# A change to a kernel

A Trainium2 kernel in raw Bass. Each change is traced through the code before it is run; then its result is given, and at the end why.

## The inputs

From the reference program:

~~~python
kernel_name = 'mk_vit_tower_d1_tok_img1024_r4_a1b711'
~~~

The reference program's inputs, by name, type and shape:

~~~text
x: float32 [16, 512, 256, 4]
L0_tok_weight: float32 [256, 4]
L0_tok_weighted_sum: float32 [256, 256]
L0_attn_wq: float32 [256, 1024]
L0_attn_wk: float32 [256, 1024]
L0_attn_wv: float32 [256, 1024]
L0_attn_wo: float32 [1024, 256]
L0_attn_proj: float32 [64, 64]
L0_attn_w1: float32 [256, 1024]
L0_attn_b1: float32 [1024]
L0_attn_w2: float32 [1024, 256]
L0_attn_b2: float32 [256]
L0_attn_g1: float32 [256]
L0_attn_beta1: float32 [256]
L0_attn_g2: float32 [256]
L0_attn_beta2: float32 [256]
L0_ffn_gate_w: float32 [9, 256]
L0_ffn_dyn_gate_w: float32 [8, 128, 256]
L0_ffn_dyn_up_w: float32 [8, 128, 256]
L0_ffn_dyn_down_w: float32 [8, 256, 128]
L0_ffn_sh_gate_w: float32 [1, 512, 256]
L0_ffn_sh_up_w: float32 [1, 512, 256]
L0_ffn_sh_down_w: float32 [1, 256, 512]
~~~

## The kernel

This version passes the check below. Parts that the changes do not touch are left out, as marked.

~~~python
import math
from contextlib import ExitStack
import concourse.bass as bass
from concourse import mybir
F32 = mybir.dt.float32
F16 = mybir.dt.float16
U32 = mybir.dt.uint32
ALU = mybir.AluOpType
ACT = mybir.ActivationFunctionType
AX = mybir.AxisListType
P = 128
T = 512
SEQS = 16
D = 256
DT = D // P
XK = 8
HEADS = 16
DH = 64
QT = HEADS * DH // P
VW = DH + 1
CH = 4
# ... lines 22 to 35 left out
TOK_SCALE = 256.0
V_SCALE = 64.0
WO_SCALE = 64.0
PHI_DOWN = 16.0
QK_SCALE = 1 / PHI_DOWN
def count(i, per, k):
    return i * per + k
def units(u, per, k):
    return count(u[0], 2 * per, u[1] * per + k)
def after(u, n):
# ... lines 46 to 48 left out
def exp_ln_tables(nc, act):
    act.add_instruction(mybir.InstLoadActFuncSet(name=nc.get_next_instruction_name(), act_func_set_id=EXP_LN_SET))
# ... lines 51 to 60 left out
def attention_phase(nc, io, w1_w, w2_w, mlp_loaded):
    with ExitStack() as ctx:
        def sb(name, shape, dt=F32):
            return ctx.enter_context(nc.sbuf_tensor(name, [P, *shape], dt))
        def sem(name):
            return ctx.enter_context(nc.semaphore(name))
# ... lines 67 to 77 left out
        with ExitStack() as pre:
            def tmp(name, shape, dt=F32):
                return pre.enter_context(nc.sbuf_tensor(name, [P, *shape], dt))
# ... lines 81 to 96 left out
            qk_hi = pre.enter_context(nc.semaphore("qk_hi"))
# ... lines 98 to 102 left out
            with nc.Block() as block:
# ... lines 104 to 136 left out
                def _(act):
                    act.dma_start(wqkT[:, 0:QT, :], io["wqT"].rearrange("(t p) n -> p t n", p=P)).then_inc(proj_loaded, 16)
                    act.dma_start(wqkT[:, QT:2 * QT, :], io["wkT"].rearrange("(t p) n -> p t n", p=P)).then_inc(proj_loaded, 16)
                    for k in range(XK):
# ... lines 141 to 143 left out
                        nc.scalar.activation(qk_h[:, k % DT, qk_cols(k)], ps[k % 2][:, :], ACT.Copy,
                                             scale=QK_SCALE).then_inc(qk_hi, 1)
# ... lines 146 to 197 left out
        def bank(name, dt=F32):
            return ctx.enter_context(nc.psum_tensor(name, [P, 2048 // (4 if dt == F32 else 2)], dt))
# ... lines 200 to 363 left out
        def _(sp):
# ... lines 365 to 370 left out
            def rows(name, u):
                return io[name][u[0], :, :, u[1] * HALF:(u[1] + 1) * HALF].rearrange("t p n -> p t n")
# ... lines 373 to 381 left out
            def clear_slots(e):
                rows = io["slot_dram"][e * SLOTS:(e + 1) * SLOTS, :].rearrange("(p n) w -> p n w", p=P)
# ... lines 384 to 422 left out
        def _(pe):
# ... lines 424 to 427 left out
            def half(u):
# ... lines 429 to 487 left out
            def scores(i, c, q):
# ... lines 489 to 493 left out
                for k, h in enumerate(quad_heads(q)):
                    rows = slice(DH * (h % 2), DH * (h % 2) + DH)
# ... lines 496 to 565 left out
        def _(act):
            exp_ln_tables(nc, act)
            def split(u, k):
                act.wait_ge(x_loaded[k], units(u, 16, 16))
                if some(units(u, XS, k + 1 - XS)):
                    act.wait_ge(tok_done, units(u, XS, k + 1 - XS))
                nc.scalar.activation(xh[:, k, :, :], xs[:, k, :, :], ACT.Copy).then_inc(xh_ready, 1)
            def h(u):
# ... lines 574 to 577 left out
                nc.scalar.activation(hT[:, :, :], pM[:, :].rearrange("p (m n) -> p m n", m=DT), ACT.Copy,
                                     scale=1 / TOK_SCALE).then_inc(h_ready, 1)
# ... lines 580 to 602 left out
            def features(w, n, bank_no, before):
# ... lines 604 to 607 left out
                nc.scalar.activation(rz[:, s, :, :], pF[bank_no][:, :].rearrange("p (b n) -> p b n", b=2), ACT.Relu,
                                     scale=-PHI_DOWN).then_inc(z_read, 1)
# ... lines 610 to 614 left out
            def values(w, n, bank_no, before):
                c, eight = 2 * w[1] + n // 2, n % 2
                act.wait_ge(v_done, units(w, VALS, n + 1))
                nc.scalar.activation(vh[:, c, 8 * eight:8 * eight + 8, 0:DH],
                                     pF[bank_no][:, :].rearrange("p (h e) -> p h e", e=DH), ACT.Copy,
                                     scale=1 / V_SCALE).then_inc(vh_ready, 1)
# ... lines 621 to 657 left out
        def _(ve):
# ... lines 659 to 748 left out
            def sums(i, c, g):
# ... lines 750 to 753 left out
                if c == 0:
# ... lines 755 to 759 left out
                    for b in range(2):
                        rows = slice(b * DH, (b + 1) * DH)
                        nc.vector.tensor_copy(kvacc[rows, pairs, b, :], found[rows, :, b, :]).then_inc(kva_ready, 1)
                else:
# ... lines 764 to 766 left out
                    for b in range(2):
                        rows = slice(b * DH, (b + 1) * DH)
# ... lines 769 to 773 left out
        def _(gp):
# ... lines 775 to 777 left out
            def split(u, k):
                gp.wait_ge(xh_ready, units(u, XS, k + 1))
                if some(units(u, XS, k + 1 - XS)):
                    gp.wait_ge(tok_done, units(u, XS, k + 1 - XS))
                nc.gpsimd.tensor_tensor(xl[:, k, :, :], xs[:, k, :, :], xh[:, k, :, :], ALU.subtract).then_inc(xl_ready, 1)
# ... lines 783 to 788 left out
            def scores_split(i, c, q):
                if q % 2 == 0:
                    gp.wait_ge(sh_ready, count(i, 16, 4 * c + q + 1))
                    nc.gpsimd.tensor_tensor(sl[:, q, :, :], sm[:, 0, :, :], sh[:, q, :, :],
                                            ALU.subtract).then_inc(sl_ready[0], 1)
            def outputs_split(i, c, g):
                n = 4 * c + g
                gp.wait_ge(oh_ready, count(i, 16, n + 1))
                nc.gpsimd.tensor_tensor(ol[:, n % 2, :], on[:, n % 2, :, :].rearrange("p a b -> p (a b)"),
                                        oh[:, n % 2, :], ALU.subtract).then_inc(ol_ready, 1)
            def sums_split(i, c, g):
# ... lines 800 to 802 left out
                nc.gpsimd.tensor_tensor(kvl[:, pairs, :, :], kvacc[:, pairs, :, :], kvh[:, pairs, :, :],
                                        ALU.subtract).then_inc(kvl_ready, 1)
            run(gp, dict(split=split, phi=phi, scores_split=scores_split, outputs_split=outputs_split,
                         sums_split=sums_split))
FT = 8
EXPERTS = 8
SLOTS = 1280
TILES = SLOTS // P
TOP = 4
ST = 4
TOKENS = SEQS * T
DUMMIES = P
W1_SCALE = 64.0
W2_SCALE = 64.0
# ... lines 817 to 828 stand in the diff
        def sem(name):
            return ctx.enter_context(nc.semaphore(name))
        w1_h, w1_l = sb("w1_h", [DT, FT * P], F16), sb("w1_l", [DT, FT * P], F16)
        w2_h, w2_l = sb("w2_h", [FT, D], F16), sb("w2_l", [FT, D], F16)
        sg_h, sg_l = sb("sg_h", [DT, 2 * ST * P], F16), sb("sg_l", [DT, 2 * ST * P], F16)
        sd_h, sd_l = sb("sd_h", [ST, D], F16), sb("sd_l", [ST, D], F16)
        gw_h, gw_l = sb("gw_h", [DT, EXPERTS + 1], F16), sb("gw_l", [DT, EXPERTS + 1], F16)
# ... lines 836 to 846 left out
        carry = sb("carry", [EXPERTS])
# ... lines 848 to 856 left out
        with ExitStack() as pre:
            def tmp(name, shape, dt=F32):
                return pre.enter_context(nc.sbuf_tensor(name, [P, *shape], dt))
# ... lines 860 to 924 left out
        gz = sb("gz", [4, T])
        gh, gl = sb("gh", [FT, T], F16), sb("gl", [FT, T], F16)
# ... lines 927 to 940 left out
        rw, m0, rank = sb("rw", [CH, EXPERTS]), sb("m0", [CH, EXPERTS]), sb("rank", [CH, EXPERTS])
        m16 = sb("m16", [CH, EXPERTS], F16)
# ... lines 943 to 945 left out
        def bank(name):
            return ctx.enter_context(nc.psum_tensor(name, [P, 512], F32))
        pW = [bank("pW0"), bank("pW1")]
# ... lines 949 to 954 stand in the diff
             "var2_done", "rs2_step", "tn2_ready", "n2h_ready", "n2l_ready")]
        (w1_done, gz_ready, gh_ready, gl_even, gl_odd, hx_added, w2_done, ht_ready, st3_ready, mv3_ready,
         rs3_step, xn_ready, xnh_ready, xnl_ready) = [sem(n) for n in (
             "w1_done", "gz_ready", "gh_ready", "gl_even", "gl_odd", "hx_added", "w2_done", "ht_ready", "st3_ready",
             "mv3_ready", "rs3_step", "xn_ready", "xnh_ready", "xnl_ready")]
        (lg_done, lg_ready, xt_done, xf_ready, gu_done, sz_ready, az_ready, ah_ready,
         al_ready, down_done, ob_ready, ob_stored) = [sem(n) for n in (
             "lg_done", "lg_ready", "xt_done", "xf_ready", "gu_done", "sz_ready",
             "az_ready", "ah_ready", "al_ready", "down_done", "ob_ready", "ob_stored")]
        (route, route_exp, mask_ready, cum_done, cum_read, routed, rows_sent, pads_zeroed) = [sem(n) for n in (
            "route", "route_exp", "mask_ready", "cum_done", "cum_read", "routed", "rows_sent", "pads_zeroed")]
        passed = sem("passed2")
        def run(engine, s):
            def body(i, before, after):
# ... lines 969 to 986 left out
                if before:
                    s["gate_up"](i - 1, after, (0,))
                if after:
                    s["shift2"](i + 1)
                if before:
                    s["gate_up"](i - 1, after, (1,))
                s["norm3"](i)
# ... lines 994 to 1010 stand in the diff
            s["scale2"](0)
            s["shift2"](0)
# ... lines 1013 to 1015 left out
                body(i, True, True)
            body(SEQS - 2, True, True)
# ... lines 1018 to 1023 stand in the diff
            return type(i) is int and i == 0
        block = ctx.enter_context(nc.Block())
        @block.sync
        def _(sp):
# ... lines 1028 to 1031 left out
            def store_out(i):
                rows = io["out"][0:TOKENS, :].rearrange("(s c p) n -> s p c n", c=CH, p=P)
                sp.wait_ge(ob_ready, count(i, CH, CH))
                sp.dma_start(rows[i], ob[:, :, :]).then_inc(ob_stored, 16)
            load(1)
            load(2)
            load(3)
            store_out(0)
            for i in range(2, SEQS - 2):
# ... lines 1041 to 1046 stand in the diff
        @block.tensor
        def _(pe):
            def three(out, wh, wl, mh, ml, first, last):
                pe.matmul(out, wh, mh, start=first, stop=False, skip_group_check=True)
                pe.matmul(out, wl, mh, start=False, stop=False, skip_group_check=True)
# ... lines 1052 to 1065 stand in the diff
                mm.then_inc(var2_done, 1)
            def w1(i, before, js):
                if js[0] == 0:
                    pe.wait_ge(n2h_ready, count(i, DT, DT))
                    pe.wait_ge(n2l_ready, count(i, DT, DT))
                for j in js:
                    if j >= 2:
                        pe.wait_ge(gz_ready, count(i, FT, j - 1))
                    elif not (type(i) is int and i < 2):
                        pe.wait_ge(az_ready, count(i, ST, -ST))
# ... lines 1076 to 1080 left out
            def w2(i, js):
# ... lines 1082 to 1094 left out
                for j in js:
                    pe.wait_ge(gh_ready, count(i, FT, j + 1))
                    pe.wait_ge(gl_odd if j % 2 else gl_even, count(i, FT // 2, j // 2 + 1))
# ... lines 1098 to 1101 left out
                if js[-1] == FT - 1:
                    mm.then_inc(w2_done, 1)
            def gate_up(i, after, js):
                if js[0] == 0:
                    pe.wait_ge(xf_ready, count(i, 2, 2))
                for j in js:
                    g, u = (pW[0], pW[1]) if j % 2 == 0 else (pA[0], pA[1])
                    if j >= 2:
                        pe.wait_ge(az_ready, count(i, ST, j - 1))
                    elif j == 0 and after is not None:
                        pe.wait_ge(gz_ready, count(i + 1, FT, FT))
                    elif j == 0:
                        pe.wait_ge(gz_ready, FT * SEQS)
                    elif after:
# ... lines 1116 to 1122 stand in the diff
                            mm = three(out[:, :], sg_h[:, t, cols], sg_l[:, t, cols], xnh[:, t, :], xnl[:, t, :],
                                       t == 0, t == DT - 1)
                        mm.then_inc(gu_done, 1)
            def down(i, ks):
                pe.wait_ge(ht_ready, 2 * SEQS if i == SEQS - 1 else count(i + 1, 2, 2))
                for k in ks:
                    pe.wait_ge(ah_ready, count(i, ST, k + 1))
                    pe.wait_ge(al_ready, count(i, ST, k + 1))
                    for c in range(CH):
                        toks = slice(c * P, (c + 1) * P)
                        mm = three(pY[c % 2][:, c // 2 * D:(c // 2 + 1) * D], ah[:, k, toks], al[:, k, toks],
                                   sd_h[:, k, :], sd_l[:, k, :], k == 0 and c < 2, k == ST - 1)
                if ks[-1] == ST - 1:
                    mm.then_inc(down_done, 1)
            def logits(i):
# ... lines 1138 to 1143 stand in the diff
                    for t in range(DT):
# ... lines 1145 to 1159 stand in the diff
                            w = (part * DT + t) * 2 + c
                            words = slice((part * DT + t) * P // 2, (part * DT + t + 1) * P // 2)
                            mm = pe.transpose(bank16[:, w * P:(w + 1) * P],
                                              xt[:, i % XT, 2 * half + c, words].bitcast(F16), ident16[:, :])
# ... lines 1164 to 1173 stand in the diff
                        first = False
                    if c < CH:
                        mm = pe.matmul(out, upto16[:, :], m16[:, c, :], start=first, stop=True, skip_group_check=True)
                        first = False
                mm.then_inc(cum_done, 1)
            def nothing(i, *rest):
                pass
# ... lines 1181 to 1190 stand in the diff
                for m in range(DT):
# ... lines 1192 to 1204 stand in the diff
                    act.wait_ge(tn2_ready, count(i, DT, 0))
                nc.scalar.activation(rs2[:, :], ln2[:, :], ACT.Exp, scale=-0.5).then_inc(rs2_step, 1)
            def shift2(i):
                for m in range(DT):
                    act.wait_ge(tn2_ready, count(i, DT, m + 1))
                    if not at_start(i):
                        act.wait_ge(w1_done, count(i, FT, 0))
                    nc.scalar.activation(n2h[:, m, :], tn2[:, m, :], ACT.Identity,
                                         bias=vecs[:, 1, m:m + 1]).then_inc(n2h_ready, 1)
            def w1(i, before, js):
                for j in js:
                    act.wait_ge(w1_done, count(i, FT, j + 1))
                    if j >= 4 or not at_start(i):
# ... lines 1218 to 1223 stand in the diff
                    act.wait_ge(ob_ready, count(i, CH, -CH))
                for b in range(2):
# ... lines 1226 to 1231 stand in the diff
                if i > 0:
                    act.wait_ge(xn_ready, count(i, CH, 0))
                nc.scalar.activation(rs3[:, :], ln3[:, :], ACT.Exp, scale=-0.5).then_inc(rs3_step, 1)
            def norm3(i):
# ... lines 1236 to 1238 left out
                for half in range(2):
                    act.wait_ge(xn_ready, count(i, CH, 2 * half + 2))
                    nc.scalar.activation(xt[:, i % XT, 2 * half:2 * half + 2, 0:D // 2].bitcast(F16),
                                         xn[:, 2 * half:2 * half + 2, :], ACT.Copy).then_inc(xnh_ready, 1)
            def gate_up(i, after, js):
                for j in js:
                    g = pW[0] if j % 2 == 0 else pA[0]
                    act.wait_ge(gu_done, count(i, 2 * ST, 2 * j + 1))
                    if j >= 2 or not at_start(i):
                        act.wait_ge(az_ready, count(i, ST, j - 1))
                    nc.scalar.activation(sz[:, j % 2, :], g[:, :], ACT.Silu, scale=1 / SH_SCALE).then_inc(sz_ready, 1)
            def logits(i):
                act.wait_ge(lg_done, count(i, 1, 1))
                if not at_start(i):
# ... lines 1253 to 1278 stand in the diff
            def centre2(i):
                ve.wait_ge(mean2_done, count(i, 1, 1))
                if not at_start(i):
                    ve.wait_ge(tn2_ready, count(i, DT, 0))
                for m in range(DT):
                    nc.vector.tensor_tensor(xc2[:, m, :], x1[:, m, :], pA[0][:, :], ALU.subtract).then_inc(xc2_ready, 1)
            def scale2(i):
                ve.wait_ge(rs2_step, count(i, 2, 2))
                ve.wait_ge(xc2_ready, count(i, DT, DT))
# ... lines 1288 to 1290 left out
                for m in range(DT):
                    nc.vector.scalar_tensor_tensor(tn2[:, m, :], xc2[:, m, :], vecs[:, 0, m:m + 1], rs2[:, :],
                                                   ALU.mult, ALU.mult).then_inc(tn2_ready, 1)
            def shift2(i):
                for m in range(DT):
                    ve.wait_ge(tn2_ready, count(i, DT, m + 1))
                    ve.wait_ge(n2h_ready, count(i, DT, m + 1))
                    nc.vector.scalar_tensor_tensor(n2l[:, m, :], tn2[:, m, :], vecs[:, 1, m:m + 1], n2h[:, m, :],
                                                   ALU.add, ALU.subtract).then_inc(n2l_ready, 1)
            def w1(i, before, js):
# ... lines 1301 to 1313 stand in the diff
                    ve.wait_ge(xn_ready, count(i, CH, 0))
                for b in range(2):
                    ve.wait_ge(ht_ready, count(i, 2, b + 1))
# ... lines 1317 to 1321 left out
            def norm3(i):
# ... lines 1323 to 1327 left out
                for c in range(CH):
                    nc.vector.tensor_scalar(xn[:, c, :], ht[:, i % 2, c, :], mv3[:, c, 0:1], rs3[:, c:c + 1],
                                            ALU.subtract, ALU.mult).then_inc(xn_ready, 1)
            def gate_up(i, after, js):
                for j in js:
                    u = pW[1] if j % 2 == 0 else pA[1]
                    ve.wait_ge(gu_done, count(i, 2 * ST, 2 * j + 2))
                    ve.wait_ge(sz_ready, count(i, ST, j + 1))
                    if j >= 2 or not at_start(i):
                        ve.wait_ge(al_ready, count(i, ST, j - 1))
                    nc.vector.scalar_tensor_tensor(az[:, j % 2, :], u[:, :], 1 / SH_SCALE, sz[:, j % 2, :],
                                                   ALU.mult, ALU.mult).then_inc(az_ready, 1)
                    ve.wait_ge(az_ready, count(i, ST, j + 1))
# ... lines 1341 to 1348 stand in the diff
                ve.wait_ge(routed, count(i, 1, 1))
                ve.wait_ge(ht_ready, count(i, 2, 2))
                if not at_start(i):
                    ve.wait_ge(ob_stored, count(i, 16, 0))
                ve.wait_ge(down_done, count(i, 1, 1))
                for c in range(CH):
                    nc.vector.scalar_tensor_tensor(ob[:, c, :], pY[c % 2][:, c // 2 * D:(c // 2 + 1) * D], w8[:, c:c + 1],
                                                   ht[:, i % 2, c, :],
                                                   ALU.mult, ALU.add).then_inc(ob_ready, 1)
            def flat(t):
                return t[:, :, :].rearrange("p c e -> p (c e)")
            def routing(i, lo, hi):
                E = EXPERTS
                state = [0]
                def link(make):
                    state[0] += 1
                    if lo < state[0] <= hi:
                        make().then_inc(route, 1)
                        ve.wait_ge(route, count(i, ROUTE_STEPS, state[0]))
# ... lines 1368 to 1380 left out
                lead, ex, cprev, su, mu, mf, t1, t2, gd = few
# ... lines 1382 to 1408 left out
                link(lambda: V.scalar_tensor_tensor(t2[:, :, :], rank[:, :, :], TOP - 0.5, t2[:, :, :],
                                                    ALU.is_lt, ALU.mult))
                link(lambda: V.tensor_tensor(rw[:, :, :], mu[:, :, :], t2[:, :, :], ALU.mult))
                link(lambda: V.tensor_reduce(s1[:, :], rw[:, :, :], AX.X, ALU.add))
                link(lambda: V.reciprocal(r1_[:, :], s1[:, :]))
                link(lambda: V.tensor_tensor(rw[:, :, :], rw[:, :, :], per_chunk(r1_), ALU.mult))
                link(lambda: V.tensor_scalar(m0[:, :, :], rw[:, :, :], 0.0, None, ALU.is_gt))
                assert state[0] == MASK_AFTER
# ... lines 1417 to 1425 stand in the diff
                    ve.wait_ge(cum_read, count(i, 1, 1))
                link(lambda: V.tensor_scalar(t2[:, :, :], mf[:, :, :], 1.0, 1e30, ALU.subtract, ALU.mult))
                link(lambda: V.tensor_tensor(ml9[:, :, 0:E], lg[:, :, 0:E], mf[:, :, :], ALU.mult))
                link(lambda: V.tensor_tensor(ml9[:, :, 0:E], ml9[:, :, 0:E], t2[:, :, :], ALU.add))
                link(lambda: V.tensor_copy(ml9[:, :, E], lg[:, :, E]))
                link(lambda: V.tensor_reduce(mx[:, :], ml9[:, :, :], AX.X, ALU.max))
                link(lambda: V.tensor_tensor(ml9[:, :, :], ml9[:, :, :], mx[:, :].unsqueeze(2).broadcast_to([P, CH, E + 1]),
# ... lines 1433 to 1459 left out
                if hi == ROUTE_STEPS:
                    if i >= 1:
                        ve.wait_ge(rows_sent, count(i, 16 * CH * TOP, 0))
                    V.scalar_tensor_tensor(slot_u[:, :, :], slot_f[:, :, :], -1.0, far[:, :, :],
                                           ALU.add, ALU.add).then_inc(routed, 1)
                assert state[0] == ROUTE_STEPS, state
            def logits(i):
# ... lines 1467 to 1480 stand in the diff
                gp.wait_ge(x0_in, count(i, 16, 16))
                gp.wait_ge(at_in, count(i, 16, 16))
                if not at_start(i):
                    gp.wait_ge(xc2_ready, count(i, DT, 0))
                    gp.wait_ge(mean2_done, count(i, 1, 0))
                    gp.wait_ge(hx_ready, count(i, DT, 0))
                for m in range(DT):
                    nc.gpsimd.tensor_tensor(x1[:, m, :], x0b[:, m, :], atb[:, m, :], ALU.add).then_inc(x1_ready, 1)
            def w1(i, before, js):
                for j in (j for j in js if j % 2 == 0):
                    gp.wait_ge(gh_ready, count(i, FT, j + 1))
                    nc.gpsimd.tensor_tensor(gl[:, j, :], gz[:, j % 4, :], gh[:, j, :], ALU.subtract).then_inc(gl_even, 1)
                    if before and not (type(i) is int and i < 2):
                        send(i - 2, *((1, (2,)), (1, (3,)), (2, (0,)), (2, (1,)))[j // 2])
            def sums(i):
# ... lines 1496 to 1499 left out
                for m in range(DT):
                    nc.gpsimd.tensor_tensor(hx[:, m, :], hb[:, m, :], x1[:, m, :], ALU.add).then_inc(hx_ready, 1)
            def gate_up(i, after, js):
# ... lines 1503 to 1507 left out
            def low3(i, half):
                gp.wait_ge(xnh_ready, count(i, 2, half + 1))
                if half == 0 and i >= XT:
                    gp.wait_ge(rows_sent, count(i - XT + 1, 16 * CH * TOP, 0))
                    gp.wait_ge(xt_done, count(i - XT, 2, 2))
                rows_ = xt[:, i % XT, 2 * half:2 * half + 2, :]
                nc.gpsimd.tensor_tensor(rows_[:, :, D // 2:D].bitcast(F16), xn[:, 2 * half:2 * half + 2, :],
                                        rows_[:, :, 0:D // 2].bitcast(F16), ALU.subtract).then_inc(xnl_ready, 1)
            def rows_ahead(i):
# ... lines 1517 to 1531 left out
            def nothing(i, *rest):
# ... lines 1533 to 1536 left out
            def counts(i):
                pass
            def down(i, ks):
# ... lines 1540 to 1551 left out
            def w2(i, js):
                if js[0] > 0 and not (type(i) is int and i < 2):
                    send(i - 2, 2, (2, 3))
                    send(i - 2, 3, range(TOP))
            def mean2(i):
                if type(i) is int and i < 2:
# ... lines 1558 to 1577 stand in the diff
        def sem(name):
            return ctx.enter_context(nc.semaphore(name))
# ... lines 1580 to 1587 stand in the diff
        ah, al = sb("ah3", [2, 2 * P], F16), sb("al3", [2, 2 * P], F16)
        yb = sb("yb", [4, D])
        pT = [bank("pT3a"), bank("pT3b")]
# ... lines 1591 to 1598 stand in the diff
        d_done, y_ready = sem("d_done"), sem("y_ready")
        added = [sem(f"added{n}") for n in range(4)]
        passed = sem("passed")
        ALL = EXPERTS * GROUPS
        def landed(engine, n):
            engine.wait_ge(added[n % 4], 16 * (n // 4 + 1))
        block = ctx.enter_context(nc.Block())
        @block.sync
        def _(sp):
            def rows(g):
                e, part = g // GROUPS, g % GROUPS
                if g >= RING:
                    landed(sp, 2 * (g - RING))
                    landed(sp, 2 * (g - RING) + 1)
                table = io["slot_dram"][e * SLOTS:(e + 1) * SLOTS, :].rearrange("(p n) w -> p n w", p=P)
                sp.dma_start(xg[:, g % RING, :, :], table[:, 2 * part:2 * part + 2, :]).then_inc(rows_in[g % RING], 16)
            def weights(e):
# ... lines 1616 to 1630 stand in the diff
            def three(out, wh_, wl_, mh, ml, first, last):
                pe.matmul(out, wh_, mh, start=first, stop=False, skip_group_check=True)
                pe.matmul(out, wl_, mh, start=False, stop=False, skip_group_check=True)
                return pe.matmul(out, wh_, ml, start=False, stop=last, skip_group_check=True)
            def turn(g):
                pe.wait_ge(rows_in[g % RING], 16 * (g // RING + 1))
                if g >= 2:
                    pe.wait_ge(xf_ready, g - 1)
# ... lines 1639 to 1645 left out
            def gate_up(g):
                e = g // GROUPS
                if g % GROUPS == 0:
                    pe.wait_ge(wh_ready, e + 1)
                    pe.wait_ge(wl_ready, e + 1)
                pe.wait_ge(xf_ready, g + 1)
                if g >= 2:
                    pe.wait_ge(az_ready, g - 1)
# ... lines 1654 to 1659 left out
            def down(g):
# ... lines 1661 to 1681 left out
        def _(act):
            def split(e):
                act.wait_ge(w_in[e % 2], 16 * (e // 2 + 1))
                if e >= 2:
                    act.wait_ge(d_done, (e - 1) * GROUPS)
                nc.scalar.activation(wh[:, e % 2, :], wf[:, e % 2, :], ACT.Copy, scale=DYN_SCALE).then_inc(wh_ready, 1)
            def silu(g):
                act.wait_ge(gu_done, g + 1)
                if g >= 2:
                    act.wait_ge(az_ready, g - 1)
                nc.scalar.activation(sz[:, g % 2, :], pG[g % 2][:, 0:2 * P], ACT.Silu,
                                     scale=1 / DYN_SCALE).then_inc(sz_ready, 1)
            def weigh(g):
                act.wait_ge(d_done, g + 1)
                for b in range(2):
                    n, w = 2 * g + b, ROW_W + g // GROUPS
                    if n >= 4:
# ... lines 1699 to 1705 stand in the diff
                silu(g)
                if g > 0:
# ... lines 1708 to 1710 left out
        def _(ve):
            def split(e):
                ve.wait_ge(wh_ready, e + 1)
                nc.vector.scalar_tensor_tensor(wl[:, e % 2, :], wf[:, e % 2, :], DYN_SCALE, wh[:, e % 2, :],
                                               ALU.mult, ALU.subtract).then_inc(wl_ready, 1)
            def features(g):
# ... lines 1717 to 1719 left out
                nc.vector.tensor_copy(xf[:, g % 2, :, :], pT[g % 2][:, :].bitcast(F16).rearrange(
                    "p (w n) -> p w n", n=2 * P)).then_inc(xf_ready, 1)
            def hidden(g):
                s = g % 2
                ve.wait_ge(sz_ready, g + 1)
                nc.vector.scalar_tensor_tensor(az[:, s, :], pG[s][:, 2 * P:], 1 / DYN_SCALE, sz[:, s, :],
                                               ALU.mult, ALU.mult).then_inc(az_ready, 1)
                ve.wait_ge(az_ready, g + 1)
                if g >= 2:
                    ve.wait_ge(d_done, g - 1)
# ... lines 1730 to 1736 stand in the diff
                    features(g + 1)
                if g % GROUPS == 1 and g // GROUPS + 1 < EXPERTS:
                    split(g // GROUPS + 1)
                hidden(g)
        @block.gpsimd
        def _(gp):
            identity(nc, gp, ident[:, :], made, 0)
            for n in range(2 * ALL):
# ... lines 1745 to 1748 left out
                gp.sem_inc(passed, 1)
                nc.gpsimd.indirect_dma_start(io["out"], bass.IndirectOffsetOnAxis(xg[:, n // 2 % RING, n % 2, ROW_ID:ROW_ID + 1], 0),
# ... lines 1751 to 1756 stand in the diff
        w1_w = ctx.enter_context(nc.sbuf_tensor("w1_w", [P, DT, FT * P], F32))
# ... lines 1758 to 1765 stand in the diff
    from concourse.bass_utils import run_bass_kernel_spmd
    def plain(a):
# ... lines 1768 to 1800 left out
    io, launch = {}, {}
    for name, v in arrays.items():
        launch[f"in_{name}"] = v
        io[name] = nc.dram_tensor(f"in_{name}", list(v.shape), mybir.dt.from_np(v.dtype), kind="ExternalInput").ap()
    io["out"] = nc.dram_tensor("out_rows", [TOKENS + DUMMIES, D], F32, kind="ExternalOutput").ap()
    for name in ("h_dram", "x0_dram", "at_dram"):
        io[name] = nc.dram_tensor(name, [SEQS, DT, P, T], F32, kind="Internal").ap()
    io["xrow_dram"] = nc.dram_tensor("xrow_dram", [TOKENS + DUMMIES, 2 * D], F16, kind="Internal").ap()
    io["list_dram"] = nc.dram_tensor("list_dram", [EXPERTS * SLOTS, 2], U32, kind="Internal").ap()
# ... lines 1810 to 1812 left out
~~~

## The check

Each version is built for the chip and then run in the instruction-level simulator with its race detector on. The run must end, and the outputs must be finite and agree with the reference within bounds. A version can fail by a data race, a semaphore race, a deadlock, NaN or inf, wrong values, a read of memory that it has not written, or a refusal by the build. The simulator fills memory that was never written with NaN and refuses most reads of bytes that still belong to an earlier tile.

## Change 1, to the kernel above

~~~diff
--- before.py
+++ after.py
@@ -817,12 +817,15 @@
 GATE_SCALE = 8.0
 SH_SCALE = 16.0
 SHD_SCALE = 16.0
+DYN_SCALE = 8.0
+WCOLS = 2 * DT * P + D
 FAR = 1.0e6
 ROW_ID = D
 ROW_W = D + 1
 ROW = 272
 XT = 3
-def mlp_phase(nc, io, w1_w, w2_w, mlp_loaded):
+COUNTS = 64
+def mlp_phase(nc, io, w1_w, w2_w, mlp_loaded, ew):
     with ExitStack() as ctx:
         def sb(name, shape, dt=F32):
             return ctx.enter_context(nc.sbuf_tensor(name, [P, *shape], dt))
@@ -949,6 +952,7 @@
         pY = [bank("pY0"), bank("pY1")]
         pA = [bank("pA0"), bank("pA1")]
         pL = bank("pL")
+        pX = bank("pX")
         (x1_ready, hb_ready, hx_ready, mean2_done, xc2_ready, sq2_ready, var2_done, rs2_step,
          tn2_ready, n2h_ready, n2l_ready) = [sem(n) for n in (
              "x1_ready", "hb_ready", "hx_ready", "mean2_done", "xc2_ready", "sq2_ready",
@@ -994,17 +998,21 @@
                 if before:
                     s["gate_up"](i - 1, after, (2,))
                 s["low3"](i, 0)
+                s["low3"](i, 1)
                 if before:
                     s["gate_up"](i - 1, after, (3,))
-                s["low3"](i, 1)
+                    s["rest"](i - 1)
                 s["rows_ahead"](i)
+                s["turn_rows"](i, 0)
                 if before:
+                    s["exp2"](i - 1)
                     s["down"](i - 1, (0, 1))
-                s["turn_rows"](i, before, 0)
+                s["turn_rows"](i, 1)
                 if before:
-                    s["down"](i - 1, (2, 3))
-                s["turn_rows"](i, before, 1)
+                    s["down"](i - 1, (2,))
                 s["logits"](i)
+                if before:
+                    s["down"](i - 1, (3,))
             s["mean2"](0)
             s["centre2"](0)
             s["var2"](0)
@@ -1018,6 +1026,8 @@
             body(SEQS - 1, True, False)
             s["mask"](SEQS - 1)
             s["counts"](SEQS - 1)
+            s["exp2"](SEQS - 1)
+            s["rest"](SEQS - 1)
             s["gate_up"](SEQS - 1, None, range(ST))
             s["down"](SEQS - 1, range(ST))
         def at_start(i):
@@ -1041,6 +1051,8 @@
                 load(i + 2)
                 store_out(i - 1)
             store_out(SEQS - 3)
+            for e in range(2):
+                sp.dma_start(ew.wf[:, e, :], io["dyn_w"][e]).then_inc(ew.w_in[e], 16)
             store_out(SEQS - 2)
             store_out(SEQS - 1)
             sp.wait_ge(ob_stored, 16 * SEQS)
@@ -1052,14 +1064,14 @@
                 return pe.matmul(out, wh, ml, start=False, stop=last, skip_group_check=True)
             def mean2(i):
                 pe.wait_ge(x1_ready, count(i, DT, DT))
-                if not (type(i) is int and i < 2):
-                    pe.wait_ge(xf_ready, count(i, 2, -2))
+                if i >= 3:
+                    pe.wait_ge(az_ready, count(i, ST, -2 * ST))
                 for t in range(DT):
                     mm = pe.matmul(pA[0][:, :], ones[:, :], x1[:, t, :], start=(t == 0), stop=(t == DT - 1))
                 mm.then_inc(mean2_done, 1)
             def var2(i):
-                if not (type(i) is int and i < 2):
-                    pe.wait_ge(cum_read, count(i, 1, -1))
+                if i >= 3:
+                    pe.wait_ge(az_ready, count(i, ST, -2 * ST))
                 pe.wait_ge(sq2_ready, count(i, DT, DT))
                 for t in range(DT):
                     mm = pe.matmul(pA[1][:, :], ones[:, :], sq2[:, t, :], start=(t == 0), stop=(t == DT - 1))
@@ -1116,7 +1128,7 @@
                         pe.wait_ge(xc2_ready, count(i + 2, DT, DT))
                         pe.wait_ge(rs2_step, count(i + 2, 2, 1))
                     else:
-                        pe.wait_ge(cum_read, count(i, 1, 1))
+                        pe.wait_ge(az_ready, count(i, ST, 0))
                     for out, base in ((g, 0), (u, ST * P)):
                         cols = slice(base + j * P, base + (j + 1) * P)
                         for t in range(DT):
@@ -1138,6 +1150,7 @@
                 pe.wait_ge(xf_ready, count(i, 2, 2))
                 if i > 0:
                     pe.wait_ge(lg_ready, count(i, 1, 0))
+                    pe.wait_ge(cum_read, count(i, 1, 0))
                 n = EXPERTS + 1
                 for c in range(CH):
                     toks = slice(c * P, (c + 1) * P)
@@ -1145,15 +1158,12 @@
                         mm = three(pL[:, c * n:(c + 1) * n], xnh[:, t, toks], xnl[:, t, toks], gw_h[:, t, :],
                                    gw_l[:, t, :], c == 0 and t == 0, t == DT - 1)
                 mm.then_inc(lg_done, 1)
-            def turn_rows(i, before, half):
+            def turn_rows(i, half):
                 pe.wait_ge(xnh_ready, count(i, 2, half + 1))
                 pe.wait_ge(xnl_ready, count(i, 2, half + 1))
-                if before:
-                    pe.wait_ge(az_ready, count(i, ST, 0))
-                else:
-                    pe.wait_ge(xc2_ready, count(i + 1, DT, DT))
-                    pe.wait_ge(rs2_step, count(i + 1, 2, 1))
-                bank16 = pA[half][:, :].bitcast(F16)
+                if i > 0 or half > 0:
+                    pe.wait_ge(xf_ready, count(i, 2, half))
+                bank16 = pX[:, :].bitcast(F16)
                 for part in range(2):
                     for t in range(DT):
                         for c in range(2):
@@ -1164,10 +1174,10 @@
                 mm.then_inc(xt_done, 1)
             def counts(i):
                 pe.wait_ge(mask_ready, count(i, 1, 1))
-                pe.wait_ge(xf_ready, count(i, 2, 2))
+                pe.wait_ge(lg_ready, count(i, 1, 1))
                 first = True
                 for c in range(CH + 1):
-                    out = pA[1][:, c * EXPERTS:(c + 1) * EXPERTS]
+                    out = pL[:, COUNTS + c * EXPERTS:COUNTS + (c + 1) * EXPERTS]
                     for before in range(c):
                         mm = pe.matmul(out, ones16[:, :], m16[:, before, :], start=first, stop=before == CH - 1,
                                        skip_group_check=True)
@@ -1181,10 +1191,13 @@
             run(pe, dict(mean2=mean2, var2=var2, w1=w1, w2=w2, gate_up=gate_up, down=down,
                          centre2=nothing, scale2=nothing, shift2=nothing, mask=nothing, sums3=nothing,
                          rstd3=nothing, norm3=nothing, low3=nothing, rows_ahead=nothing, logits=logits,
-                         turn_rows=turn_rows, counts=counts))
+                         rest=nothing, exp2=nothing, turn_rows=turn_rows, counts=counts))
         @block.scalar
         def _(act):
             def mean2(i):
+                if at_start(i):
+                    residual(0)
+            def residual(i):
                 act.wait_ge(h_in, count(i, 16, 16))
                 if not at_start(i):
                     act.wait_ge(hx_ready, count(i, DT, 0))
@@ -1192,13 +1205,12 @@
                     nc.scalar.activation(hb[:, m, :], hb_in[:, m, :], ACT.Identity,
                                          bias=vecs[:, 2, m:m + 1]).then_inc(hb_ready, 1)
             def centre2(i):
+                exp_ln_tables(nc, act)
                 for m in range(DT):
                     act.wait_ge(xc2_ready, count(i, DT, m + 1))
                     nc.scalar.activation(sq2[:, m, :], xc2[:, m, :], ACT.Square).then_inc(sq2_ready, 1)
             def var2(i):
                 act.wait_ge(var2_done, count(i, 1, 1))
-                if type(i) is int and i < 2:
-                    exp_ln_tables(nc, act)
                 nc.scalar.activation(ln2[:, :], pA[1][:, :], ACT.Ln, bias=EPS).then_inc(rs2_step, 1)
                 act.wait_ge(rs2_step, count(i, 2, 1))
                 if not at_start(i):
@@ -1218,6 +1230,10 @@
                         act.wait_ge(gl_odd if j % 2 else gl_even, count(i, FT // 2, j // 2 - 1))
                     nc.scalar.activation(gz[:, j % 4, :], pW[j % 2][:, :], ACT.Gelu, scale=1 / W1_SCALE,
                                          bias=b1m[:, j:j + 1]).then_inc(gz_ready, 1)
+                    act.wait_ge(gz_ready, count(i, FT, j + 1))
+                    if j == 0 and not at_start(i):
+                        act.wait_ge(w2_done, count(i, 1, 0))
+                    nc.scalar.activation(gh[:, j, :], gz[:, j % 4, :], ACT.Copy).then_inc(gh_ready, 1)
             def sums3(i):
                 act.wait_ge(w2_done, count(i, 1, 1))
                 if i >= 2:
@@ -1226,6 +1242,8 @@
                     nc.scalar.activation(ht[:, i % 2, b:CH:2, :], pY[b][:, :].rearrange("p (c n) -> p c n", c=2), ACT.Copy,
                                          scale=1 / W2_SCALE).then_inc(ht_ready, 1)
             def rstd3(i):
+                if i == SEQS - 1:
+                    exp_ln_tables(nc, act)
                 act.wait_ge(mv3_ready, count(i, CH, CH))
                 nc.scalar.activation(ln3[:, :], mv3[:, :, 1], ACT.Ln, bias=EPS).then_inc(rs3_step, 1)
                 act.wait_ge(rs3_step, count(i, 2, 1))
@@ -1253,26 +1271,33 @@
                     act.wait_ge(routed, count(i, 1, 0))
                 nc.scalar.activation(lg[:, :, :], pL[:, 0:CH * (EXPERTS + 1)].rearrange("p (c e) -> p c e", c=CH),
                                      ACT.Copy, scale=1 / GATE_SCALE).then_inc(lg_ready, 1)
-                exp_ln_tables(nc, act)
+                if i == 0:
+                    exp_ln_tables(nc, act)
                 act.wait_ge(route, count(i, ROUTE_STEPS, EXP1_AFTER))
                 nc.scalar.activation(few[1][:, :, :], few[0][:, :, :], ACT.Exp).then_inc(route_exp, 1)
-            def turn_rows(i, before, half):
+            def low3(i, half):
+                if half == 0 and i < SEQS - 1:
+                    residual(i + 1)
+            def turn_rows(i, half):
                 act.wait_ge(xt_done, count(i, 2, half + 1))
                 if i > 0:
                     act.wait_ge(gu_done, count(i, 2 * ST, 0))
                     act.wait_ge(lg_done, count(i, 1, 0))
                 nc.scalar.activation(xf[:, :, :, half * 2 * P:(half + 1) * 2 * P].rearrange("p a t n -> p (a t) n"),
-                                     pA[half][:, :].bitcast(F16).rearrange("p (w n) -> p w n", n=2 * P),
+                                     pX[:, :].bitcast(F16).rearrange("p (w n) -> p w n", n=2 * P),
                                      ACT.Copy).then_inc(xf_ready, 1)
-            def counts(i):
+            def exp2(i):
                 exp_ln_tables(nc, act)
                 act.wait_ge(route, count(i, ROUTE_STEPS, EXP2_AFTER))
                 nc.scalar.activation(e9[:, :, :], ml9[:, :, :], ACT.Exp).then_inc(route_exp, 1)
             def nothing(i, *rest):
                 pass
             run(act, dict(mean2=mean2, centre2=centre2, var2=var2, scale2=nothing, shift2=shift2, mask=nothing, w1=w1,
-                          w2=nothing, sums3=sums3, rstd3=rstd3, norm3=norm3, low3=nothing, rows_ahead=nothing,
-                          gate_up=gate_up, down=nothing, logits=logits, turn_rows=turn_rows, counts=counts))
+                          w2=nothing, sums3=sums3, rstd3=rstd3, norm3=norm3, low3=low3, rows_ahead=nothing,
+                          gate_up=gate_up, down=nothing, logits=logits, turn_rows=turn_rows, counts=nothing,
+                          rest=nothing, exp2=exp2))
+            act.wait_ge(ew.w_in[0], 16)
+            nc.scalar.activation(ew.wh[:, 0, :], ew.wf[:, 0, :], ACT.Copy, scale=DYN_SCALE).then_inc(ew.wh_ready, 1)
         @block.vector
         def _(ve):
             ve.memset(xt[:, :, :, ROW_W + EXPERTS:ROW], 0).then_inc(pads_zeroed, 1)
@@ -1301,13 +1326,11 @@
                 if js[0] == 0 and not at_start(i):
                     ve.wait_ge(w2_done, count(i, 1, 0))
                 for j in js:
-                    ve.wait_ge(gz_ready, count(i, FT, j + 1))
-                    nc.vector.tensor_copy(gh[:, j, :], gz[:, j % 4, :]).then_inc(gh_ready, 1)
                     if j % 2 == 1:
                         ve.wait_ge(gh_ready, count(i, FT, j + 1))
                         nc.vector.tensor_tensor(gl[:, j, :], gz[:, j % 4, :], gh[:, j, :], ALU.subtract).then_inc(gl_odd, 1)
                     if before:
-                        routing(i - 1, EXP1_AFTER + 2 * j, EXP1_AFTER + 2 * j + 2)
+                        routing(i - 1, EXP1_AFTER + 3 * j, EXP1_AFTER + 3 * j + 3)
             def sums3(i):
                 if i > 0:
                     ve.wait_ge(rs3_step, count(i, 2, 0))
@@ -1341,8 +1364,6 @@
                     if not at_start(i):
                         ve.wait_ge(down_done, count(i, 1, 0))
                     nc.vector.tensor_copy(ah[:, j, :], az[:, j % 2, :]).then_inc(ah_ready, 1)
-                    if after is not None and j < ST - 1:
-                        routing(i, ROUTE_CUTS[j], ROUTE_CUTS[j + 1])
             def down(i, ks):
                 if ks[-1] < ST - 1:
                     return
@@ -1417,9 +1438,9 @@
                 if lo < MASK_AFTER <= hi:
                     V.tensor_copy(m16[:, :, :], m0[:, :, :]).then_inc(mask_ready, 1)
                 wait(cum_done, 1, 1)
-                link(lambda: V.tensor_tensor(t1[:, :, :], pA[1][:, 0:CH * E].rearrange("p (c e) -> p c e", c=CH),
+                link(lambda: V.tensor_tensor(t1[:, :, :], pL[:, COUNTS:COUNTS + CH * E].rearrange("p (c e) -> p c e", c=CH),
                                              carry[:, :].unsqueeze(1).broadcast_to([P, CH, E]), ALU.add))
-                link(lambda: V.tensor_tensor(carry[:, :], carry[:, :], pA[1][:, CH * E:(CH + 1) * E], ALU.add))
+                link(lambda: V.tensor_tensor(carry[:, :], carry[:, :], pL[:, COUNTS + CH * E:COUNTS + (CH + 1) * E], ALU.add))
                 if lo < state[0] <= hi:
                     V.scalar_tensor_tensor(mf[:, :, :], t1[:, :, :], SLOTS + 0.5, m0[:, :, :],
                                            ALU.is_lt, ALU.mult).then_inc(cum_read, 1)
@@ -1467,14 +1488,20 @@
                 ve.wait_ge(lg_ready, count(i, 1, 1))
                 routing(i, 0, EXP1_AFTER)
             def mask(i):
-                routing(i, EXP1_AFTER + (0 if type(i) is int and i == SEQS - 1 else 2 * FT), MASK_AFTER)
+                routing(i, EXP1_AFTER + (0 if i == SEQS - 1 else 3 * FT), MASK_AFTER)
             def counts(i):
-                routing(i, MASK_AFTER, ROUTE_STEPS if type(i) is int and i == SEQS - 1 else ROUTE_CUTS[0])
+                routing(i, MASK_AFTER, COUNTED_AFTER)
+            def rest(i):
+                routing(i, COUNTED_AFTER, ROUTE_STEPS)
             def nothing(i, *rest):
                 pass
             run(ve, dict(mean2=nothing, centre2=centre2, var2=nothing, scale2=scale2, shift2=shift2, mask=mask, w1=w1,
                          w2=nothing, sums3=sums3, rstd3=nothing, norm3=norm3, low3=nothing, rows_ahead=nothing,
-                         gate_up=gate_up, down=down, logits=logits, turn_rows=nothing, counts=counts))
+                         gate_up=gate_up, down=down, logits=logits, turn_rows=nothing, counts=counts,
+                         rest=rest, exp2=nothing))
+            ve.wait_ge(ew.wh_ready, 1)
+            nc.vector.scalar_tensor_tensor(ew.wl[:, 0, :], ew.wf[:, 0, :], DYN_SCALE, ew.wh[:, 0, :],
+                                           ALU.mult, ALU.subtract).then_inc(ew.wl_ready, 1)
         @block.gpsimd
         def _(gp):
             def rows(i):
@@ -1558,20 +1585,19 @@
                     rows(i)
             run(gp, dict(mean2=mean2, centre2=nothing, var2=var2, scale2=nothing, shift2=nothing, mask=nothing, w1=w1,
                          w2=w2, sums3=nothing, rstd3=nothing, norm3=nothing, low3=low3, rows_ahead=rows_ahead,
-                         gate_up=gate_up, down=down, logits=nothing, turn_rows=nothing, counts=counts))
+                         gate_up=gate_up, down=down, logits=nothing, turn_rows=nothing, counts=counts,
+                         rest=nothing, exp2=nothing))
             gp.wait_ge(rows_sent, 16 * CH * TOP * SEQS)
 ROUTE_STEPS = 51
 EXP1_AFTER = 2
 MASK_AFTER = 28
+COUNTED_AFTER = 30
 EXP2_AFTER = 36
-ROUTE_CUTS = (43, 46, 49, ROUTE_STEPS)
-DYN_SCALE = 8.0
-WCOLS = 2 * DT * P + D
 GROUPS = TILES // 2
 PG = 2 * GROUPS
 PT = 2 * TILES
-RING = 6
-def routed_phase(nc, io):
+RING = 12
+def routed_phase(nc, io, ew):
     with ExitStack() as ctx:
         def sb(name, shape, dt=F32):
             return ctx.enter_context(nc.sbuf_tensor(name, [P, *shape], dt))
@@ -1580,8 +1606,8 @@
         def bank(name):
             return ctx.enter_context(nc.psum_tensor(name, [P, 512], F32))
         ident = sb("ident3", [P], F16)
-        wf = sb("wf", [2, WCOLS])
-        wh, wl = sb("wh", [2, WCOLS], F16), sb("wl", [2, WCOLS], F16)
+        wf, wh, wl = ew.wf, ew.wh, ew.wl
+        w_in, wh_ready, wl_ready = ew.w_in, ew.wh_ready, ew.wl_ready
         xg = sb("xg", [RING, 2, ROW], U32)
         xf = sb("xf", [2, 2 * DT, 2 * P], F16)
         sz, az = sb("sz3", [2, 2 * P]), sb("az3", [2, 2 * P])
@@ -1591,8 +1617,6 @@
         pG = [bank("pG3a"), bank("pG3b")]
         pD = [bank("pD3a"), bank("pD3b")]
         made = sem("made3")
-        w_in = [sem("w_in0"), sem("w_in1")]
-        wh_ready, wl_ready = sem("wh_ready"), sem("wl_ready")
         rows_in = [sem(f"rows_in{n}") for n in range(RING)]
         t_done, xf_ready, gu_done = sem("t_done"), sem("xf_ready"), sem("gu_done3")
         sz_ready, az_ready, ah_ready, al_ready = sem("sz_ready3"), sem("az_ready3"), sem("ah_ready3"), sem("al_ready3")
@@ -1616,15 +1640,11 @@
                 if e >= 2:
                     sp.wait_ge(wl_ready, e - 1)
                 sp.dma_start(wf[:, e % 2, :], io["dyn_w"][e]).then_inc(w_in[e % 2], 16)
-            rows(0)
-            weights(0)
-            rows(1)
-            weights(1)
-            for g in range(2, RING):
+            for g in range(RING):
                 rows(g)
             for g in range(RING, ALL):
-                if g % GROUPS == 2 and g // GROUPS + 1 < EXPERTS:
-                    weights(g // GROUPS + 1)
+                if g % GROUPS == RING % GROUPS:
+                    weights(g // GROUPS)
                 rows(g)
         @block.tensor
         def _(pe):
@@ -1699,7 +1719,6 @@
                         landed(act, n - 4)
                     nc.scalar.activation(yb[:, n % 4, :], pD[g % 2][:, b * D:(b + 1) * D], ACT.Copy,
                                          scale=xg[:, g % RING, b, w:w + 1].bitcast(F32)).then_inc(y_ready, 1)
-            split(0)
             for g in range(ALL):
                 if g % GROUPS == 1 and g // GROUPS + 1 < EXPERTS:
                     split(g // GROUPS + 1)
@@ -1730,7 +1749,6 @@
                 nc.vector.tensor_copy(ah[:, s, :], az[:, s, :]).then_inc(ah_ready, 1)
                 ve.wait_ge(ah_ready, g + 1)
                 nc.vector.tensor_tensor(al[:, s, :], az[:, s, :], ah[:, s, :], ALU.subtract).then_inc(al_ready, 1)
-            split(0)
             features(0)
             for g in range(ALL):
                 if g + 1 < ALL:
@@ -1751,6 +1769,14 @@
                                              yb[:, n % 4, :], None, compute_op=ALU.add).then_inc(added[n % 4], 16)
             for n in range(2 * ALL - 4, 2 * ALL):
                 landed(gp, n)
+class ExpertWeights:
+    def __init__(self, nc, ctx):
+        self.wf = ctx.enter_context(nc.sbuf_tensor("wf", [P, 2, WCOLS], F32))
+        self.wh = ctx.enter_context(nc.sbuf_tensor("wh", [P, 2, WCOLS], F16))
+        self.wl = ctx.enter_context(nc.sbuf_tensor("wl", [P, 2, WCOLS], F16))
+        self.w_in = [ctx.enter_context(nc.semaphore(f"w_in{e}")) for e in range(2)]
+        self.wh_ready = ctx.enter_context(nc.semaphore("wh_ready"))
+        self.wl_ready = ctx.enter_context(nc.semaphore("wl_ready"))
 def build(nc, io):
     io["slot_dram"] = nc.dram_tensor("slot_dram", [EXPERTS * SLOTS, ROW], U32, kind="Internal").ap()
     with ExitStack() as ctx:
@@ -1758,8 +1784,9 @@
         w2_w = ctx.enter_context(nc.sbuf_tensor("w2_w", [P, FT, D], F32))
         mlp_loaded = ctx.enter_context(nc.semaphore("mlp_loaded"))
         attention_phase(nc, io, w1_w, w2_w, mlp_loaded)
-        mlp_phase(nc, io, w1_w, w2_w, mlp_loaded)
-    routed_phase(nc, io)
+        ew = ExpertWeights(nc, ctx)
+        mlp_phase(nc, io, w1_w, w2_w, mlp_loaded, ew)
+        routed_phase(nc, io, ew)
 def kernel(**inputs):
     import numpy as np
     import concourse.bacc as bacc
~~~

### Trace

1. Hunks in order.
- Constants: DYN_SCALE and WCOLS move up, COUNTS = 64 is new, and mlp_phase takes `ew`.
- New bank pX.
- `run` order: both low3 halves come before gate_up(3). New stages `rest` and `exp2` appear. down is cut into (0,1), (2,), (3,), and logits comes before the last cut.
- SP: two weight DMAs into ew.wf.
- PE: mean2, var2 and the last gate_up arm wait on az_ready. turn_rows uses pX. counts uses pL columns 64 to 103.
- ACT: residual moves to low3, gh is written here, table loads move, exp2 is new, and wh slot 0 is written after `run`.
- VE: gh copy removed, routing cuts of 3 per j, `rest`, wl slot 0.
- Routed phase: RING = 12, shared weights, new SP order.

2. PSUM space. pW, pY and pA hold two banks each, and pL and pX one each: 8 banks of 2 KiB, the whole 16 KiB per partition. It fits exactly.

3. pX. `turn_rows` writes 8 blocks of 128 two-byte columns, 2048 bytes. Can half 1 overwrite half 0 before ACT reads it? The wait is `pe.wait_ge(xf_ready, count(i, 2, half))`: for i=0 half 1 it is 1, for i=5 half 0 it is 10, for i=15 half 1 it is 31. Each is the increment of the preceding ACT copy, and i=0 half 0 has no earlier user.

4. pL. Logits use columns 0 to 35, counts 64 to 103, in one bank. Each group's first matmul clears the bank's has_written bits, but, as the Trainium skill's PSUM page states, not the data. Logits and counts are sequential on PE, so neither group is open when the other starts. ACT's read of logits(i) ends at lg_ready = i+1, which counts(i) waits for. VE's two reads are links that each wait on `route`, and cum_read follows them; logits(i) waits `cum_read, count(i, 1, 0)` = i, thus counts(i-1) has been read. No bank conflict remains.

5. pA. Removed waits are xf_ready and cum_read, whose users have left pA. The remaining writers are mean2 and var2 of m=i+1 and odd gate_up slices. mean2(m) waits az_ready 4(m-2): m=3 gives 4, gate_up(0); m=15 gives 52, gate_up(12), the newest one issued by then. m<3 has no earlier gate_up. Against centre2(m-1), x1_ready(m) comes after gp's wait on `xc2_ready, count(i, DT, 0)`. Against Ln(m-1), sq2(m) comes from ACT after `act.wait_ge(rs2_step, count(i, 2, 1))`.
gate_up j=1 waits for xc2_ready and rs2_step of i+2; in the tail gate_up(14) waits az_ready 56 and gate_up(15) waits 60. mean2(15) was already read, because gate_up(13) waited for it.

6. gh on ACT. j=0 waits w2_done = i, so PE has finished with gh of i-1; w2(i-1) itself waited for all gl_even and gl_odd, so VE and gp have also read it. gz slot j%4 is rewritten after the gl count j//2-1, meaning j-4 is subtracted; that gl needed gh_ready, so ACT's own read of the slot is complete. VE lost its gz_ready wait, yet gh_ready j+1 comes after ACT's wait on gz_ready j+1. gp's even gl is ordered by the same gh_ready.

7. Routing cuts. w1 covers 2+3j to 5+3j: j=0 is 2 to 5, j=7 is 23 to 26. mask covers 26 to 28, counts 28 to 30, rest 30 to 51. The last sequence takes 2 to 28 in mask. Links 29 and 30 are t1 and carry, so `if lo < state[0] <= hi` fires at 30 in counts, and in rest 30 < 30 is false. The cum_read increment therefore occurs once.

8. exp2 and rest, is there a cycle? ACT does turn_rows(i,0), then exp2(i-1) waiting route 36. turn_rows(i,0) needs PE past gate_up(i-1,3), hence az of slices before rest on VE. VE rest reaches step 36 without PE, then takes route_exp from exp2. PE turn_rows(i,1) waits, besides xnh_ready and xnl_ready, only for the ACT copy before exp2. ACT logits waits routed = i, which rest(i-1) gives. rest's final wait asks for rows_sent 256(i-1); the printed sends of i-2 stand in w1(i) and w2(i), earlier on gp. In the tail exp2(15) and rest(15) pair likewise.

9. down in three cuts. PE sets start only at k=0 and increments only when ks ends at 3; pY stays open while pL is written, a different bank. VE returns for (0,1) and (2,), and on (3,) reads w8 after logits(i) ran only steps 1 and 2. gp's down body (lines 1540 to 1551) is left out, so whether its sends repeat when ks is cut differently cannot be checked.

10. residual(i+1) in low3(i,0). It waits h_in i+2 and hx_ready 2(i+1), that is sums(i). SP's load order still gets hb_ready in the same body. The consumer is gp `sums(i+1)`, whose call site is left out. If it stood before gp's gate_up(i-1,0), VE gate_up(i-1,2) would lack al_ready and ACT would never reach low3. If it stands at rows_ahead, which needs hx_ready before writing x1 of i+2, all is ordered. The printed lines do not decide it.

11. Tables. logits loads exp/ln by hand only at i=0; later exp2(i-1) loads it, with only Copy between. rstd3(15) loads its own. Per the Trainium skill's ScalarE page, a compiler pass places a load before every activation that needs one, so a moved hand load need not leave a wrong table.

12. Shared weights. ew lives in build's ctx over both phases. wf slots 0 and 1 arrive with w_in 16 each; ACT writes wh[0] after w_in[0], VE writes wl[0] after wh_ready 1. Split(0) is removed on both engines, so the counts stay e+1. split(1) at g=1 waits w_in[1] 16, issued in the earlier phase.

13. Routed SP. GROUPS = 5, ALL = 40, 12 % 5 = 2: weights(2) at g=12, weights(3) at 17, weights(7) at 37, each once. weights(3) follows rows(16), which waits for group 4; split(3) is needed at g=11, and rows up to 11 were loaded without a wait. weights(7) follows rows(36), needing group 24, while split(7) is at g=31. wl_ready e-1 is met by split(e-2). No cycle appears.

14. Space. ew adds 6144+3072+3072 = 12288 bytes; xg grows from 13056 to 26112. The phase totals cannot be formed from the printed declarations.

15. Weighing. No printed line yields a fault. The riskiest new access is counts sharing bank pL, closed by `pe.wait_ge(lg_ready, count(i, 1, 1))` and `pe.wait_ge(cum_read, count(i, 1, 0))`. The residue is the unseen call of sums (a hang) and gp's down. The forecast is a pass.

Verdict before the run: it passes the check (chance of passing: 75 in 100).

### Result

The version passed the check. It also gave the right result on a Trainium2 chip.

## Why change 1 passed

A near version deadlocked:

~~~text
DeadlockException: Deadlock detected!
simulate(): machine quiescent with 51 timeline(s) still parked — deadlock:
  core 0 I-36800: parked on SemWait { wait: SyncWait { sync_type: semaphore, id: 179, ant_name: Some("hb_ready"), wait_mode: sem_ge_imm, wait_value: Some(6), wait_reg: None }, receive_overhead_ns: 0 }
  core 0 I-37151: parked on SemWait { wait: SyncWait { sync_type: semaphore, id: 209, ant_name: Some("az_ready"), wait_mode: sem_ge_imm, wait_value: Some(4), wait_reg: None }, receive_overhead_ns: 29 }
~~~

From that version to this one:

~~~diff
--- before.py
+++ after.py
@@ -1065,12 +1065,12 @@
             def mean2(i):
                 pe.wait_ge(x1_ready, count(i, DT, DT))
-                if not (type(i) is int and i < 2):
-                    pe.wait_ge(az_ready, count(i, ST, -ST))
+                if i >= 3:
+                    pe.wait_ge(az_ready, count(i, ST, -2 * ST))
                 for t in range(DT):
                     mm = pe.matmul(pA[0][:, :], ones[:, :], x1[:, t, :], start=(t == 0), stop=(t == DT - 1))
                 mm.then_inc(mean2_done, 1)
             def var2(i):
-                if not (type(i) is int and i < 2):
-                    pe.wait_ge(az_ready, count(i, ST, -ST))
+                if i >= 3:
+                    pe.wait_ge(az_ready, count(i, ST, -2 * ST))
                 pe.wait_ge(sq2_ready, count(i, DT, DT))
                 for t in range(DT):
~~~

The riskiest spot is the new PE wait in `mean2` and `var2`. Both write the banks `pA`, which odd `gate_up` slices also use, so the wait must be late enough to protect those reads yet not ask for work queued behind it.

`gate_up(i)` at j=1 waits `xc2_ready, count(i + 2, DT, DT)` and `rs2_step, count(i + 2, 2, 1)`, so sequence m's `mean2` and `var2` must get through before `gate_up(m-2)` can finish. The newest set they may ask for is `gate_up(m-3)`, with `az_ready` at 4(m-2). `if i >= 3:` and `count(i, ST, -2 * ST)` ask for just that: m=3 waits for 4, while m=2 waits for nothing.

The near version used `count(i, ST, -ST)`, which is 4 at m=2. That means all of `gate_up(0)`, whose j=1 needs `mean2(2)`: a cycle. The message's wait for `az_ready` 4 is likely this one, I-37151. The parked `hb_ready` 6 is likely downstream: its sixth increment comes from `residual(2)` in ACT's `low3(1, 0)`, behind the stalled work. The waiting line is not printed.

The wait is also sufficient: each `az` write waits for `sz_ready`, so both banks' readers are done. The rule comes from the code's order.

The trace in hindsight. Step 5 decided it: it counted m=3 as 4 and m=15 as 52, "the newest one issued by then". The call site of `mean2` is left out, but the j=1 wait on `xc2_ready` supports that order. Step 15 named the shared `pL` as riskiest instead.

Step 10 is false in "ACT would never reach low3". With `al_ready` missing, VE stops at j=2, but PE and ACT need only `az_ready` 1 of that set there, given at j=0, and `low3` precedes `gate_up(3)`. No printed wait stops ACT. Its "h_in i+2" counts loads, not the semaphore's value: `count(i, 16, 16)` taken at i+1 is 16(i+2).

Steps 9 and 10 rested on left-out lines: gp's `down` and the call site of `sums`. The pass settles that neither fails the check. Step 14 formed no total; the build found room.

To carry over. When a wait that guards a shared PSUM bank is moved to another semaphore, compute its value for the first guarded trip and check that those increments do not depend on instructions queued behind the wait on the same engine.
